# Embedding and item bf16 splits exchanged, embedding preparation pipelined in two halves, index loads merged, and gathers and engine queues reordered

A Trainium2 kernel in raw Bass, reviewed for correctness before it was run.

## The reference

~~~python
import numpy as np
import jax
import jax.numpy as jnp
def _softmax(x, axis=-1):
    return jax.nn.softmax(x, axis=axis)
def _gelu(x):
    return jax.nn.gelu(x, approximate=True)
def _silu(x):
    return jax.nn.silu(x)
def _sigmoid(x):
    return jax.nn.sigmoid(x)
def _layernorm(x, axis=-1, eps=1e-05):
    m = jnp.mean(x, axis=axis, keepdims=True)
    v = jnp.var(x, axis=axis, keepdims=True)
    return (x - m) / jnp.sqrt(v + eps)
def _scatter_add(tgt, idx, src, axis=0):
    return tgt.at[idx].add(src)
def _segment_sum(src, seg, n):
    return jax.ops.segment_sum(src, seg, n)
kernel_name = 'mk_rec_standalone_d1_rec_r8_42060e'
def setup_inputs(seed: int=0):
    np.random.seed(seed)
    _w = jnp.asarray
    def _rec_inputs():
        import jax
        import jax.numpy as jnp
        _rk = jax.random.key(seed)
        r_users = jax.random.randint(jax.random.fold_in(_rk, 1), (1024,), 2, 9997, jnp.int32)
        r_items = jax.random.randint(jax.random.fold_in(_rk, 2), (1024,), 23, 99925, jnp.int32)
        return (r_users, r_items)
    r_users, r_items = _rec_inputs()
    def _L0_rec_setup():
        import jax, jax.numpy as jnp
        import numpy as np
        NUM_USERS = 1250
        NUM_ITEMS = 12500
        EMBED_DIM = 64
        BATCH = 512
        key = jax.random.key(seed)
        k1, k2, k3, k4, k5 = jax.random.split(key, 5)
        user_emb = jax.random.normal(k1, (NUM_USERS, EMBED_DIM), dtype=jnp.float32)
        item_emb = jax.random.normal(k2, (NUM_ITEMS, EMBED_DIM), dtype=jnp.float32)
        social_weight = jax.random.normal(k3, (NUM_USERS, NUM_USERS), dtype=jnp.float32)
        users = jax.random.randint(k4, (BATCH,), 0, NUM_USERS, dtype=jnp.int64)
        items = jax.random.randint(k5, (BATCH,), 0, NUM_ITEMS, dtype=jnp.int64)
        return {'user_emb': user_emb, 'item_emb': item_emb, 'social_weight': social_weight, 'users': users, 'items': items}
    _L0_rec_all = _L0_rec_setup()
    _L0_rec_in = {k: v for k, v in _L0_rec_all.items() if k in ('user_emb', 'item_emb', 'social_weight')}
    del _L0_rec_all
    return {'r_users': r_users, 'r_items': r_items, 'L0_rec_user_emb': _L0_rec_in['user_emb'], 'L0_rec_item_emb': _L0_rec_in['item_emb'], 'L0_rec_social_weight': _L0_rec_in['social_weight']}
def reference(r_users, r_items, L0_rec_user_emb, L0_rec_item_emb, L0_rec_social_weight):
    import jax
    import jax.numpy as jnp
    def _L0_rec_ref(user_emb, item_emb, social_weight, users, items):
        import jax, jax.numpy as jnp
        import numpy as np
        NUM_USERS = 1250
        NUM_ITEMS = 12500
        EMBED_DIM = 64
        BATCH = 512
        bu = user_emb[users]
        bi = item_emb[items]
        pos = jnp.sum(bu * bi, axis=-1)
        social_scores = jnp.einsum('bd,ud->bu', bi, user_emb)
        bw = social_weight[users]
        social_influence = jnp.sum(bw * social_scores, axis=-1)
        return pos + social_influence
    y = _L0_rec_ref(L0_rec_user_emb, L0_rec_item_emb, L0_rec_social_weight, r_users, r_items)
    return y
_drawn_inputs = setup_inputs
def setup_inputs(seed=0):
    import zlib
    import numpy as np
    out = dict(_drawn_inputs(seed))
    spreads = {}
    factors = {}
    for name, (base, spread) in spreads.items():
        noise = np.random.default_rng([zlib.crc32(name.encode()), seed]).standard_normal(out[name].shape)
        drawn = base * np.exp(spread * noise) if base else spread * noise
        out[name] = jnp.asarray(drawn.astype(out[name].dtype))
    for name, factor in factors.items():
        out[name] = (out[name] * factor).astype(out[name].dtype)
    return out
~~~

## The kernel before

This version passed the check below.

~~~python
import concourse.bass as bass
from concourse import mybir
from contextlib import ExitStack
def build_rec_scores(nc, users, items, user_emb, item_emb, user_rows, out):
    fp32, bf16, i32, u32 = mybir.dt.float32, mybir.dt.bfloat16, mybir.dt.int32, mybir.dt.uint32
    ALU = mybir.AluOpType
    P = 128
    BATCH = users.shape[0]
    USERS, DIM = user_emb.shape
    ITEMS = item_emb.shape[0]
    WIDTH = USERS + DIM
    TILES = BATCH // P
    FULL = USERS // P
    REST = USERS - FULL * P
    BLOCKS = FULL + 1
    HALF = BLOCKS // 2
    HALF_COLS = HALF * P
    BANK = 512
    CHUNKS = [(c, min(BANK, WIDTH - c)) for c in range(0, WIDTH, BANK)]
    ctx = ExitStack()
    with ctx:
        def sb(name, shape, dt):
            return ctx.enter_context(nc.sbuf_tensor(name, shape, dt))
        def sem(name):
            return ctx.enter_context(nc.semaphore(name))
        raw_idx = sb("raw_idx", [P, 2, TILES], i32)
        wrap = sb("wrap", [P, 2, TILES], fp32)
        wrapped = sb("wrapped", [P, 2, TILES], fp32)
        idx = sb("idx", [P, 2, TILES], i32)
        ones = sb("ones", [P, P], bf16)
        ident = sb("ident", [P, P], bf16)
        emb = sb("emb", [P, BLOCKS, DIM], fp32)
        emb_rest = sb("emb_rest", [P, BLOCKS, DIM], fp32)
        emb_parts = sb("emb_parts", [P, BLOCKS, 5, DIM], bf16)
        moving = sb("moving", [P, 3, WIDTH], bf16)
        item = sb("item", [P, TILES, DIM], fp32)
        item_rest = sb("item_rest", [P, TILES, DIM], fp32)
        item_parts = sb("item_parts", [P, TILES, 3, DIM], bf16)
        item_t = sb("item_t", [P, TILES, 2, P], bf16)
        rows = sb("rows", [P, TILES, WIDTH], fp32)
        prod = sb("prod", [P, WIDTH], fp32)
        res = sb("res", [P, TILES], fp32)
        scores = [ctx.enter_context(nc.psum_tensor(f"scores{i}", [P, len(CHUNKS) * BANK], fp32)) for i in range(2)]
        turn = ctx.enter_context(nc.psum_tensor("turn", [P, 2 * BANK], fp32))
        turn_banks = turn[:, :].bitcast(bf16).rearrange("p (a c) -> p a c", a=2)
        emb_turn = [s[:, 0:2 * BANK].bitcast(bf16).rearrange("p (a c) -> p a c", a=2) for s in scores] + [turn_banks]
        STACKS = (1, 3, 0)
        items_in = sem("items_in")
        users_in = sem("users_in")
        tail_zeroed = sem("tail_zeroed")
        emb_in = sem("emb_in")
        emb_tail_in = sem("emb_tail_in")
        wrap_done = sem("wrap_done")
        wrapped_done = sem("wrapped_done")
        items_ready = sem("items_ready")
        users_ready = sem("users_ready")
        ones_ready = sem("ones_ready")
        ident_ready = sem("ident_ready")
        ext_ready = sem("ext_ready")
        emb_hi = sem("emb_hi")
        emb_r = sem("emb_r")
        emb_mid = sem("emb_mid")
        emb_lo = sem("emb_lo")
        emb_turned = sem("emb_turned")
        moved_act = sem("moved_act")
        moved_dve = sem("moved_dve")
        item_in = [sem(f"item_in{t}") for t in range(TILES)]
        rows_in = [sem(f"rows_in{t}") for t in range(TILES)]
        item_hi = sem("item_hi")
        item_r = sem("item_r")
        item_mid = sem("item_mid")
        item_lo = sem("item_lo")
        item_turned = sem("item_turned")
        item_ready = sem("item_ready")
        scored = sem("scored")
        tile_done = sem("tile_done")
        out_done = sem("out_done")
        block = ctx.enter_context(nc.Block())
        @block.sync
        def _(sp):
            sp.dma_start(raw_idx[:, 0, :], items.rearrange("(p t) -> p t", t=TILES)).then_inc(items_in, 16)
            sp.dma_start(emb[:, 0:FULL, :],
                         user_emb[0:FULL * P, :].rearrange("(k p) d -> p k d", p=P)).then_inc(emb_in, 16)
            sp.wait_ge(tail_zeroed, 1)
            sp.dma_start(emb[0:REST, FULL, :], user_emb[FULL * P:USERS, :]).then_inc(emb_tail_in, 16)
            sp.wait_ge(tile_done, TILES)
            sp.dma_start(out.rearrange("(p t) -> p t", t=TILES), res[:, :]).then_inc(out_done, 16)
            sp.wait_ge(out_done, 16)
        @block.gpsimd
        def _(pool):
            nc.gpsimd.memset(ones[:, :], 1.0).then_inc(ones_ready, 1)
            pool.wait_ge(ones_ready, 1)
            nc.gpsimd.affine_select(out=ident[:, :], in_=ones[:, :], pattern=[[-1, P]], compare_op=ALU.is_equal,
                                    fill=0.0, base=0, channel_multiplier=1).then_inc(ident_ready, 1)
            for t in range(TILES):
                if t == 0:
                    pool.wait_ge(items_ready, 1)
                nc.gpsimd.indirect_dma_start(item[:, t, :], None, item_emb,
                                             bass.IndirectOffsetOnAxis(idx[:, 0, t:t + 1].bitcast(u32), 0)
                                             ).then_inc(item_in[t], 16)
                if t == 0:
                    pool.wait_ge(users_ready, 1)
                nc.gpsimd.indirect_dma_start(rows[:, t, :], None, user_rows,
                                             bass.IndirectOffsetOnAxis(idx[:, 1, t:t + 1].bitcast(u32), 0)
                                             ).then_inc(rows_in[t], 16)
        @block.tensor
        def _(pe):
            pe.wait_ge(ident_ready, 1)
            pe.wait_ge(emb_lo, 1)
            for s in range(3):
                for a in range(2):
                    for k in range(a * HALF, (a + 1) * HALF):
                        n = P if k < FULL else REST
                        c = (k - a * HALF) * P
                        stack = emb_parts[0:n, k, STACKS[s]:STACKS[s] + 2, :].rearrange("p a d -> p (a d)")
                        last = nc.tensor.transpose(emb_turn[s][:, a, c:c + n], stack, ident[0:n, 0:n])
                    last.then_inc(emb_turned, 1)
            def turn_item(t):
                pe.wait_ge(item_lo, t + 1)
                if t < 2:
                    pe.wait_ge(moved_act, 3)
                    pe.wait_ge(moved_dve, 3)
                else:
                    pe.wait_ge(item_ready, t - 1)
                for a in range(2):
                    last = nc.tensor.transpose(turn_banks[:, t % 2, a * P:(a + 1) * P],
                                               item_parts[:, t, a:a + 2, :].rearrange("p a d -> p (a d)"),
                                               ident[:, :])
                last.then_inc(item_turned, 1)
            turn_item(0)
            pe.wait_ge(ext_ready, 2)
            for t in range(TILES):
                if t + 1 < TILES:
                    turn_item(t + 1)
                pe.wait_ge(item_ready, t + 1)
                if t >= 2:
                    pe.wait_ge(tile_done, t - 1)
                for s, w in enumerate((0, 0, 1)):
                    for lo, n in CHUNKS:
                        if s == 1:
                            n = min(n, USERS - lo)
                        last = nc.tensor.matmul(scores[t % 2][:, lo:lo + n], item_t[:, t, w, :],
                                                moving[:, s, lo:lo + n], start=(s == 0), stop=(s == 2))
                last.then_inc(scored, 1)
        @block.scalar
        def _(act):
            act.dma_start(raw_idx[:, 1, :], users.rearrange("(p t) -> p t", t=TILES)).then_inc(users_in, 16)
            act.wait_ge(emb_in, 16)
            act.wait_ge(emb_tail_in, 16)
            nc.scalar.copy(emb_parts[:, :, 1, :], emb[:, :, :]).then_inc(emb_hi, 1)
            act.wait_ge(emb_hi, 1)
            nc.scalar.copy(emb_parts[:, :, 2, :], emb_parts[:, :, 1, :]).then_inc(emb_hi, 1)
            act.wait_ge(emb_r, 1)
            nc.scalar.copy(emb_parts[:, :, 3, :], emb_rest[:, :, :]).then_inc(emb_mid, 1)
            act.wait_ge(emb_mid, 1)
            nc.scalar.copy(emb_parts[:, :, 4, :], emb_parts[:, :, 3, :]).then_inc(emb_mid, 1)
            for s in range(3):
                act.wait_ge(emb_turned, 2 * s + 1)
                nc.scalar.copy(moving[:, s, 0:HALF_COLS], emb_turn[s][:, 0, 0:HALF_COLS]).then_inc(moved_act, 1)
            for t in range(TILES):
                act.wait_ge(item_in[t], 16)
                nc.scalar.copy(item_parts[:, t, 1, :], item[:, t, :]).then_inc(item_hi, 1)
                act.wait_ge(item_r, t + 1)
                nc.scalar.copy(item_parts[:, t, 0, :], item_rest[:, t, :]).then_inc(item_mid, 1)
                act.wait_ge(item_turned, t + 1)
                nc.scalar.copy(item_t[:, t, :, :].rearrange("p a b -> p (a b)"),
                               turn_banks[:, t % 2, 0:2 * P]).then_inc(item_ready, 1)
        @block.vector
        def _(dve):
            nc.vector.memset(emb[(REST // 32) * 32:P, FULL, :], 0.0).then_inc(tail_zeroed, 1)
            for w, n, arrived, ready in ((0, ITEMS, items_in, items_ready), (1, USERS, users_in, users_ready)):
                dve.wait_ge(arrived, 16)
                nc.vector.tensor_scalar(wrap[:, w, :], raw_idx[:, w, :], 0.0, float(n), ALU.is_lt, ALU.mult
                                        ).then_inc(wrap_done, 1)
                dve.wait_ge(wrap_done, w + 1)
                nc.vector.tensor_tensor(wrapped[:, w, :], raw_idx[:, w, :], wrap[:, w, :], ALU.add
                                        ).then_inc(wrapped_done, 1)
                dve.wait_ge(wrapped_done, w + 1)
                nc.vector.tensor_scalar(idx[:, w, :], wrapped[:, w, :], 0.0, float(n - 1), ALU.max, ALU.min
                                        ).then_inc(ready, 1)
            dve.wait_ge(ident_ready, 1)
            nc.vector.tensor_tensor(moving[:, 0, USERS:WIDTH], ident[:, 0:DIM], ident[:, DIM:P], ALU.add
                                    ).then_inc(ext_ready, 1)
            nc.vector.tensor_copy(moving[:, 2, USERS:WIDTH], ident[:, DIM:P]).then_inc(ext_ready, 1)
            dve.wait_ge(emb_hi, 1)
            nc.vector.tensor_tensor(emb_rest[:, :, :], emb[:, :, :], emb_parts[:, :, 1, :], ALU.subtract
                                    ).then_inc(emb_r, 1)
            dve.wait_ge(emb_r, 1)
            dve.wait_ge(emb_hi, 2)
            dve.wait_ge(emb_mid, 2)
            nc.vector.tensor_tensor(emb_parts[:, :, 0, :], emb_rest[:, :, :], emb_parts[:, :, 3, :], ALU.subtract
                                    ).then_inc(emb_lo, 1)
            for s in range(3):
                dve.wait_ge(emb_turned, 2 * s + 2)
                nc.vector.tensor_copy(moving[:, s, HALF_COLS:USERS], emb_turn[s][:, 1, 0:USERS - HALF_COLS]
                                      ).then_inc(moved_dve, 1)
            def split_item(t):
                dve.wait_ge(item_hi, t + 1)
                nc.vector.tensor_tensor(item_rest[:, t, :], item[:, t, :], item_parts[:, t, 1, :], ALU.subtract
                                        ).then_inc(item_r, 1)
                dve.wait_ge(item_r, t + 1)
                dve.wait_ge(item_mid, t + 1)
                nc.vector.tensor_tensor(item_parts[:, t, 2, :], item_rest[:, t, :], item_parts[:, t, 0, :],
                                        ALU.subtract).then_inc(item_lo, 1)
            split_item(0)
            split_item(1)
            for t in range(TILES):
                if t + 2 < TILES:
                    split_item(t + 2)
                dve.wait_ge(scored, t + 1)
                dve.wait_ge(rows_in[t], 16)
                if t:
                    dve.wait_ge(tile_done, t)
                nc.vector.tensor_tensor_reduce(out=prod[:, :], in0=scores[t % 2][:, 0:WIDTH], in1=rows[:, t, :],
                                               scale=1.0, scalar=0.0, op0=ALU.mult, op1=ALU.add,
                                               accum_out=res[:, t:t + 1]).then_inc(tile_done, 1)
def kernel(r_users, r_items, L0_rec_user_emb, L0_rec_item_emb, L0_rec_social_weight):
    import numpy as _np
    import concourse.bacc as _bacc
    from concourse import mybir as _mybir
    from concourse.bass_utils import run_bass_kernel_spmd as _run
    nc = _bacc.Bacc("TRN2", target_bir_lowering=False, num_devices=1)
    user_rows = _np.concatenate([L0_rec_social_weight, L0_rec_user_emb], axis=1)
    arrays, args = {}, []
    for name, a in (("users", r_users), ("items", r_items), ("user_emb", L0_rec_user_emb),
                    ("item_emb", L0_rec_item_emb), ("user_rows", user_rows)):
        a = _np.ascontiguousarray(a)
        arrays[name] = a
        args.append(nc.dram_tensor(name, a.shape, _mybir.dt.from_np(a.dtype), kind="ExternalInput").ap())
    args.append(nc.dram_tensor("out", (r_users.shape[0],), _mybir.dt.float32, kind="ExternalOutput").ap())
    build_rec_scores(nc, *args)
    r = _run(nc, [arrays], core_ids=[0])
    return r.results[0]["out"]
~~~

## The change

The three-pass bf16 product now keeps only two stacked forms of the large user table, (mid, hi) and (hi, lo). The duplicated stacks (hi, hi), (mid, mid) and (lo, hi) move to the small per-tile item operand, so there are fewer embedding transposes and PSUM unloads. The embedding table is loaded, split, transposed and unloaded in two halves so that the engines overlap. Both id vectors arrive in one DMA, item gathers run one tile ahead of row gathers, and an early ScalarE copy is meant to take the activation table load off the critical path.

~~~diff
--- before.py
+++ after.py
@@ -1,12 +1,12 @@
 import concourse.bass as bass
 from concourse import mybir
 from contextlib import ExitStack
-def build_rec_scores(nc, users, items, user_emb, item_emb, user_rows, out):
+def build_rec_scores(nc, ids, user_emb, item_emb, user_rows, out):
     fp32, bf16, i32, u32 = mybir.dt.float32, mybir.dt.bfloat16, mybir.dt.int32, mybir.dt.uint32
     ALU = mybir.AluOpType
     P = 128
-    BATCH = users.shape[0]
+    BATCH = ids.shape[1]
     USERS, DIM = user_emb.shape
     ITEMS = item_emb.shape[0]
     WIDTH = USERS + DIM
     TILES = BATCH // P
@@ -16,8 +16,9 @@
     HALF = BLOCKS // 2
     HALF_COLS = HALF * P
     BANK = 512
     CHUNKS = [(c, min(BANK, WIDTH - c)) for c in range(0, WIDTH, BANK)]
+    assert BATCH == TILES * P and BLOCKS == 2 * HALF and 2 * DIM == P
     ctx = ExitStack()
     with ctx:
         def sb(name, shape, dt):
             return ctx.enter_context(nc.sbuf_tensor(name, shape, dt))
@@ -27,29 +28,30 @@
         wrap = sb("wrap", [P, 2, TILES], fp32)
         wrapped = sb("wrapped", [P, 2, TILES], fp32)
         idx = sb("idx", [P, 2, TILES], i32)
         ones = sb("ones", [P, P], bf16)
+        warm = sb("warm", [P, 1], bf16)
         ident = sb("ident", [P, P], bf16)
         emb = sb("emb", [P, BLOCKS, DIM], fp32)
         emb_rest = sb("emb_rest", [P, BLOCKS, DIM], fp32)
-        emb_parts = sb("emb_parts", [P, BLOCKS, 5, DIM], bf16)
-        moving = sb("moving", [P, 3, WIDTH], bf16)
+        emb_parts = sb("emb_parts", [P, BLOCKS, 3, DIM], bf16)
+        moving = sb("moving", [P, 2, WIDTH], bf16)
         item = sb("item", [P, TILES, DIM], fp32)
         item_rest = sb("item_rest", [P, TILES, DIM], fp32)
-        item_parts = sb("item_parts", [P, TILES, 3, DIM], bf16)
-        item_t = sb("item_t", [P, TILES, 2, P], bf16)
+        item_parts = sb("item_parts", [P, TILES, 5, DIM], bf16)
+        item_t = sb("item_t", [P, TILES, 3, P], bf16)
         rows = sb("rows", [P, TILES, WIDTH], fp32)
         prod = sb("prod", [P, WIDTH], fp32)
         res = sb("res", [P, TILES], fp32)
         scores = [ctx.enter_context(nc.psum_tensor(f"scores{i}", [P, len(CHUNKS) * BANK], fp32)) for i in range(2)]
         turn = ctx.enter_context(nc.psum_tensor("turn", [P, 2 * BANK], fp32))
-        turn_banks = turn[:, :].bitcast(bf16).rearrange("p (a c) -> p a c", a=2)
-        emb_turn = [s[:, 0:2 * BANK].bitcast(bf16).rearrange("p (a c) -> p a c", a=2) for s in scores] + [turn_banks]
+        item_turn = turn[:, :].bitcast(bf16).rearrange("p (a c) -> p a c", a=2)
+        emb_turn = [s[:, 0:2 * BANK].bitcast(bf16).rearrange("p (a c) -> p a c", a=2) for s in scores]
         STACKS = (1, 3, 0)
-        items_in = sem("items_in")
-        users_in = sem("users_in")
+        PASSES = (0, 0, 1)
+        ids_in = sem("ids_in")
         tail_zeroed = sem("tail_zeroed")
-        emb_in = sem("emb_in")
+        emb_in = [sem(f"emb_in{a}") for a in range(2)]
         emb_tail_in = sem("emb_tail_in")
         wrap_done = sem("wrap_done")
         wrapped_done = sem("wrapped_done")
         items_ready = sem("items_ready")
@@ -61,10 +63,10 @@
         emb_r = sem("emb_r")
         emb_mid = sem("emb_mid")
         emb_lo = sem("emb_lo")
         emb_turned = sem("emb_turned")
-        moved_act = sem("moved_act")
-        moved_dve = sem("moved_dve")
+        moved_first = sem("moved_first")
+        moved_second = sem("moved_second")
         item_in = [sem(f"item_in{t}") for t in range(TILES)]
         rows_in = [sem(f"rows_in{t}") for t in range(TILES)]
         item_hi = sem("item_hi")
         item_r = sem("item_r")
@@ -75,15 +77,20 @@
         scored = sem("scored")
         tile_done = sem("tile_done")
         out_done = sem("out_done")
         block = ctx.enter_context(nc.Block())
+        def half(a):
+            return slice(a * HALF, (a + 1) * HALF)
+        def half_cols(a):
+            return slice(a * HALF_COLS, min((a + 1) * HALF_COLS, USERS))
+        def load_emb_half(eng, a):
+            lo, hi = a * HALF, min((a + 1) * HALF, FULL)
+            eng.dma_start(emb[:, lo:hi, :],
+                          user_emb[lo * P:hi * P, :].rearrange("(k p) d -> p k d", p=P)).then_inc(emb_in[a], 16)
         @block.sync
         def _(sp):
-            sp.dma_start(raw_idx[:, 0, :], items.rearrange("(p t) -> p t", t=TILES)).then_inc(items_in, 16)
-            sp.dma_start(emb[:, 0:FULL, :],
-                         user_emb[0:FULL * P, :].rearrange("(k p) d -> p k d", p=P)).then_inc(emb_in, 16)
-            sp.wait_ge(tail_zeroed, 1)
-            sp.dma_start(emb[0:REST, FULL, :], user_emb[FULL * P:USERS, :]).then_inc(emb_tail_in, 16)
+            sp.dma_start(raw_idx[:, :, :], ids.rearrange("w (p t) -> p w t", t=TILES)).then_inc(ids_in, 16)
+            load_emb_half(sp, 1)
             sp.wait_ge(tile_done, TILES)
             sp.dma_start(out.rearrange("(p t) -> p t", t=TILES), res[:, :]).then_inc(out_done, 16)
             sp.wait_ge(out_done, 16)
         @block.gpsimd
@@ -91,119 +98,140 @@
             nc.gpsimd.memset(ones[:, :], 1.0).then_inc(ones_ready, 1)
             pool.wait_ge(ones_ready, 1)
             nc.gpsimd.affine_select(out=ident[:, :], in_=ones[:, :], pattern=[[-1, P]], compare_op=ALU.is_equal,
                                     fill=0.0, base=0, channel_multiplier=1).then_inc(ident_ready, 1)
-            for t in range(TILES):
-                if t == 0:
-                    pool.wait_ge(items_ready, 1)
+            def gather_items(t):
                 nc.gpsimd.indirect_dma_start(item[:, t, :], None, item_emb,
                                              bass.IndirectOffsetOnAxis(idx[:, 0, t:t + 1].bitcast(u32), 0)
                                              ).then_inc(item_in[t], 16)
-                if t == 0:
-                    pool.wait_ge(users_ready, 1)
+            def gather_rows(t):
                 nc.gpsimd.indirect_dma_start(rows[:, t, :], None, user_rows,
                                              bass.IndirectOffsetOnAxis(idx[:, 1, t:t + 1].bitcast(u32), 0)
                                              ).then_inc(rows_in[t], 16)
+            pool.wait_ge(items_ready, 1)
+            gather_items(0)
+            pool.wait_ge(users_ready, 1)
+            gather_rows(0)
+            gather_items(1)
+            for t in range(1, TILES):
+                if t + 1 < TILES:
+                    gather_items(t + 1)
+                gather_rows(t)
         @block.tensor
         def _(pe):
             pe.wait_ge(ident_ready, 1)
-            pe.wait_ge(emb_lo, 1)
-            for s in range(3):
-                for a in range(2):
+            def turn_emb(a):
+                pe.wait_ge(emb_lo, a + 1)
+                for s in range(2):
                     for k in range(a * HALF, (a + 1) * HALF):
                         n = P if k < FULL else REST
                         c = (k - a * HALF) * P
-                        stack = emb_parts[0:n, k, STACKS[s]:STACKS[s] + 2, :].rearrange("p a d -> p (a d)")
-                        last = nc.tensor.transpose(emb_turn[s][:, a, c:c + n], stack, ident[0:n, 0:n])
+                        last = nc.tensor.transpose(emb_turn[s][:, a, c:c + n],
+                                                   emb_parts[0:n, k, s:s + 2, :].rearrange("p a d -> p (a d)"),
+                                                   ident[0:n, 0:n])
                     last.then_inc(emb_turned, 1)
             def turn_item(t):
                 pe.wait_ge(item_lo, t + 1)
-                if t < 2:
-                    pe.wait_ge(moved_act, 3)
-                    pe.wait_ge(moved_dve, 3)
-                else:
+                if t >= 2:
                     pe.wait_ge(item_ready, t - 1)
-                for a in range(2):
-                    last = nc.tensor.transpose(turn_banks[:, t % 2, a * P:(a + 1) * P],
-                                               item_parts[:, t, a:a + 2, :].rearrange("p a d -> p (a d)"),
+                for j, s in enumerate(STACKS):
+                    last = nc.tensor.transpose(item_turn[:, t % 2, j * P:(j + 1) * P],
+                                               item_parts[:, t, s:s + 2, :].rearrange("p a d -> p (a d)"),
                                                ident[:, :])
                 last.then_inc(item_turned, 1)
+            turn_emb(0)
             turn_item(0)
+            turn_emb(1)
+            pe.wait_ge(moved_first, 2)
+            pe.wait_ge(moved_second, 2)
             pe.wait_ge(ext_ready, 2)
             for t in range(TILES):
-                if t + 1 < TILES:
-                    turn_item(t + 1)
                 pe.wait_ge(item_ready, t + 1)
                 if t >= 2:
                     pe.wait_ge(tile_done, t - 1)
-                for s, w in enumerate((0, 0, 1)):
+                for j, s in enumerate(PASSES):
                     for lo, n in CHUNKS:
-                        if s == 1:
-                            n = min(n, USERS - lo)
-                        last = nc.tensor.matmul(scores[t % 2][:, lo:lo + n], item_t[:, t, w, :],
-                                                moving[:, s, lo:lo + n], start=(s == 0), stop=(s == 2))
+                        last = nc.tensor.matmul(scores[t % 2][:, lo:lo + n], item_t[:, t, j, :],
+                                                moving[:, s, lo:lo + n], start=(j == 0), stop=(j == 2))
                 last.then_inc(scored, 1)
+                if t + 1 < TILES:
+                    turn_item(t + 1)
         @block.scalar
         def _(act):
-            act.dma_start(raw_idx[:, 1, :], users.rearrange("(p t) -> p t", t=TILES)).then_inc(users_in, 16)
-            act.wait_ge(emb_in, 16)
-            act.wait_ge(emb_tail_in, 16)
-            nc.scalar.copy(emb_parts[:, :, 1, :], emb[:, :, :]).then_inc(emb_hi, 1)
-            act.wait_ge(emb_hi, 1)
-            nc.scalar.copy(emb_parts[:, :, 2, :], emb_parts[:, :, 1, :]).then_inc(emb_hi, 1)
-            act.wait_ge(emb_r, 1)
-            nc.scalar.copy(emb_parts[:, :, 3, :], emb_rest[:, :, :]).then_inc(emb_mid, 1)
-            act.wait_ge(emb_mid, 1)
-            nc.scalar.copy(emb_parts[:, :, 4, :], emb_parts[:, :, 3, :]).then_inc(emb_mid, 1)
-            for s in range(3):
-                act.wait_ge(emb_turned, 2 * s + 1)
-                nc.scalar.copy(moving[:, s, 0:HALF_COLS], emb_turn[s][:, 0, 0:HALF_COLS]).then_inc(moved_act, 1)
-            for t in range(TILES):
+            load_emb_half(act, 0)
+            act.wait_ge(tail_zeroed, 1)
+            act.dma_start(emb[0:REST, FULL, :], user_emb[FULL * P:USERS, :]).then_inc(emb_tail_in, 16)
+            act.wait_ge(ones_ready, 1)
+            nc.scalar.copy(warm[:, :], ones[:, 0:1])
+            for a in range(2):
+                act.wait_ge(emb_in[a], 16)
+                if a == 1:
+                    act.wait_ge(emb_tail_in, 16)
+                nc.scalar.copy(emb_parts[:, half(a), 1, :], emb[:, half(a), :]).then_inc(emb_hi, 1)
+            for a in range(2):
+                act.wait_ge(emb_r, a + 1)
+                nc.scalar.copy(emb_parts[:, half(a), 0, :], emb_rest[:, half(a), :]).then_inc(emb_mid, 1)
+            def both(ap):
+                return ap[:, None, :].broadcast_to([P, 2, DIM])
+            def split_item(t):
                 act.wait_ge(item_in[t], 16)
-                nc.scalar.copy(item_parts[:, t, 1, :], item[:, t, :]).then_inc(item_hi, 1)
+                nc.scalar.copy(item_parts[:, t, 1:3, :], both(item[:, t, :])).then_inc(item_hi, 1)
                 act.wait_ge(item_r, t + 1)
-                nc.scalar.copy(item_parts[:, t, 0, :], item_rest[:, t, :]).then_inc(item_mid, 1)
+                nc.scalar.copy(item_parts[:, t, 3:5, :], both(item_rest[:, t, :])).then_inc(item_mid, 1)
+            def unload_item(t):
                 act.wait_ge(item_turned, t + 1)
                 nc.scalar.copy(item_t[:, t, :, :].rearrange("p a b -> p (a b)"),
-                               turn_banks[:, t % 2, 0:2 * P]).then_inc(item_ready, 1)
+                               item_turn[:, t % 2, 0:3 * P]).then_inc(item_ready, 1)
+            split_item(0)
+            for a in range(2):
+                act.wait_ge(emb_turned, 2 * a + 1)
+                cols = half_cols(a)
+                nc.scalar.copy(moving[:, 0, cols], emb_turn[0][:, a, 0:cols.stop - cols.start]).then_inc(moved_first, 1)
+                if a == 0:
+                    unload_item(0)
+            for t in range(1, TILES):
+                split_item(t)
+                unload_item(t)
         @block.vector
         def _(dve):
             nc.vector.memset(emb[(REST // 32) * 32:P, FULL, :], 0.0).then_inc(tail_zeroed, 1)
-            for w, n, arrived, ready in ((0, ITEMS, items_in, items_ready), (1, USERS, users_in, users_ready)):
-                dve.wait_ge(arrived, 16)
+            dve.wait_ge(ids_in, 16)
+            for w, n in enumerate((ITEMS, USERS)):
                 nc.vector.tensor_scalar(wrap[:, w, :], raw_idx[:, w, :], 0.0, float(n), ALU.is_lt, ALU.mult
                                         ).then_inc(wrap_done, 1)
-                dve.wait_ge(wrap_done, w + 1)
-                nc.vector.tensor_tensor(wrapped[:, w, :], raw_idx[:, w, :], wrap[:, w, :], ALU.add
-                                        ).then_inc(wrapped_done, 1)
-                dve.wait_ge(wrapped_done, w + 1)
+            dve.wait_ge(wrap_done, 2)
+            nc.vector.tensor_tensor(wrapped[:, :, :], raw_idx[:, :, :], wrap[:, :, :], ALU.add
+                                    ).then_inc(wrapped_done, 1)
+            dve.wait_ge(wrapped_done, 1)
+            for w, n, ready in ((0, ITEMS, items_ready), (1, USERS, users_ready)):
                 nc.vector.tensor_scalar(idx[:, w, :], wrapped[:, w, :], 0.0, float(n - 1), ALU.max, ALU.min
                                         ).then_inc(ready, 1)
             dve.wait_ge(ident_ready, 1)
-            nc.vector.tensor_tensor(moving[:, 0, USERS:WIDTH], ident[:, 0:DIM], ident[:, DIM:P], ALU.add
-                                    ).then_inc(ext_ready, 1)
-            nc.vector.tensor_copy(moving[:, 2, USERS:WIDTH], ident[:, DIM:P]).then_inc(ext_ready, 1)
-            dve.wait_ge(emb_hi, 1)
-            nc.vector.tensor_tensor(emb_rest[:, :, :], emb[:, :, :], emb_parts[:, :, 1, :], ALU.subtract
-                                    ).then_inc(emb_r, 1)
-            dve.wait_ge(emb_r, 1)
-            dve.wait_ge(emb_hi, 2)
-            dve.wait_ge(emb_mid, 2)
-            nc.vector.tensor_tensor(emb_parts[:, :, 0, :], emb_rest[:, :, :], emb_parts[:, :, 3, :], ALU.subtract
-                                    ).then_inc(emb_lo, 1)
-            for s in range(3):
-                dve.wait_ge(emb_turned, 2 * s + 2)
-                nc.vector.tensor_copy(moving[:, s, HALF_COLS:USERS], emb_turn[s][:, 1, 0:USERS - HALF_COLS]
-                                      ).then_inc(moved_dve, 1)
+            nc.vector.tensor_copy(moving[:, 0, USERS:WIDTH], ident[:, DIM:P]).then_inc(ext_ready, 1)
+            nc.vector.tensor_copy(moving[:, 1, USERS:WIDTH], ident[:, 0:DIM]).then_inc(ext_ready, 1)
+            for a in range(2):
+                dve.wait_ge(emb_hi, a + 1)
+                nc.vector.tensor_tensor(emb_rest[:, half(a), :], emb[:, half(a), :], emb_parts[:, half(a), 1, :],
+                                        ALU.subtract).then_inc(emb_r, 1)
+            for a in range(2):
+                dve.wait_ge(emb_r, a + 1)
+                dve.wait_ge(emb_mid, a + 1)
+                nc.vector.tensor_tensor(emb_parts[:, half(a), 2, :], emb_rest[:, half(a), :],
+                                        emb_parts[:, half(a), 0, :], ALU.subtract).then_inc(emb_lo, 1)
             def split_item(t):
                 dve.wait_ge(item_hi, t + 1)
                 nc.vector.tensor_tensor(item_rest[:, t, :], item[:, t, :], item_parts[:, t, 1, :], ALU.subtract
                                         ).then_inc(item_r, 1)
                 dve.wait_ge(item_r, t + 1)
                 dve.wait_ge(item_mid, t + 1)
-                nc.vector.tensor_tensor(item_parts[:, t, 2, :], item_rest[:, t, :], item_parts[:, t, 0, :],
+                nc.vector.tensor_tensor(item_parts[:, t, 0, :], item_rest[:, t, :], item_parts[:, t, 3, :],
                                         ALU.subtract).then_inc(item_lo, 1)
             split_item(0)
+            for a in range(2):
+                dve.wait_ge(emb_turned, 2 * a + 2)
+                cols = half_cols(a)
+                nc.vector.tensor_copy(moving[:, 1, cols], emb_turn[1][:, a, 0:cols.stop - cols.start]
+                                      ).then_inc(moved_second, 1)
             split_item(1)
             for t in range(TILES):
                 if t + 2 < TILES:
                     split_item(t + 2)
@@ -220,10 +248,11 @@
     from concourse import mybir as _mybir
     from concourse.bass_utils import run_bass_kernel_spmd as _run
     nc = _bacc.Bacc("TRN2", target_bir_lowering=False, num_devices=1)
     user_rows = _np.concatenate([L0_rec_social_weight, L0_rec_user_emb], axis=1)
+    ids = _np.stack([r_items, r_users])
     arrays, args = {}, []
-    for name, a in (("users", r_users), ("items", r_items), ("user_emb", L0_rec_user_emb),
+    for name, a in (("ids", ids), ("user_emb", L0_rec_user_emb),
                     ("item_emb", L0_rec_item_emb), ("user_rows", user_rows)):
         a = _np.ascontiguousarray(a)
         arrays[name] = a
         args.append(nc.dram_tensor(name, a.shape, _mybir.dt.from_np(a.dtype), kind="ExternalInput").ap())
~~~

## The check

The check is the build for the chip, then a run in the instruction-level simulator with its race detector on. The run must end, and the outputs must be finite and agree with the reference within bounds. The ways it can end:

A. it passes
B. a data race: two accesses to the same memory (SBUF, PSUM or DRAM) that nothing orders, a PSUM bank conflict among them
C. a semaphore race: a wait that different increments can meet, or an increment or clear that is not ordered with a wait and can change what the wait sees
D. deadlock or hang: instructions wait on each other for ever, whether the build finds the cycle, the simulator stops, or the run times out
E. NaN or inf turns up in an output or on the way
F. wrong values: finite, but they differ from the reference by more than the check allows
G. a read of memory that was never written or still holds another tile's data, or an access out of bounds
H. the build refuses the kernel: no space, an operand or instruction that the hardware rules do not allow, or a check of the builder such as low-precision accumulation
I. the chip stops the program with an error

## The review, before the run

Sizes: TILES = 8, FULL = 9, REST = 98, BLOCKS = 10, HALF = 5, HALF_COLS = 640, WIDTH = 1314. CHUNKS are 512, 512 and 290. The new assert holds.

**Algebra.** `emb_parts` holds mid, hi, lo at 0, 1, 2, so `moving[0]` = (mid, hi) and `moving[1]` = (hi, lo). `item_parts` holds lo, hi, hi, mid, mid, and `STACKS = (1, 3, 0)` gives (hi,hi), (mid,mid), (lo,hi). With `PASSES = (0, 0, 1)` the sum is hi·mid + hi·hi + mid·mid + mid·hi + lo·hi + hi·lo, the same six terms as before. In the extension columns, `ident[:, DIM:P]` picks the lower half twice (hi, then mid). `ident[:, 0:DIM]` picks lo in the last pass. All three passes now cover all 1314 columns, and both `moving` rows are written there under `ext_ready` 2.

**PSUM.** The two score tensors take three banks each and `turn` takes two, which makes eight.
- `emb_turn[s][:, a]` lies in bank `a` of `scores[s]`. PE increments `emb_turned` in the order (a0,s0), (a0,s1), (a1,s0), (a1,s1). ACT waits for `2 * a + 1` and DVE for `2 * a + 2`, which match s=0 and s=1.
- While PE turns half 1, the readers of half 0 are in other banks.
- The first matmul waits for `moved_first` 2 and `moved_second` 2. Score reuse waits for `tile_done` t-1.
- `turn_item(t)` reuses bank t%2 after `item_ready` t-1, so the unload of tile t-2 has finished. Embedding transposes no longer use `turn`, so dropping the old moved waits there is sound.
- The second half is 4·128 + 98 = 610 columns, exactly 1250 − 640.

**Embedding data.** The memset covers partitions 96–127 of block 9. ACT waits for `tail_zeroed` before the 98-row DMA, then for `emb_in[1]` and `emb_tail_in` before copying half 1. DVE's reads of `emb` follow through `emb_hi`. The lo step waits for `emb_r` and `emb_mid` at a+1, so `emb_lo` a+1 covers all three parts for PE. Concurrent ACT and DVE writes fall in different halves or different parts.

**Items.** `item_hi`, `item_r`, `item_mid` and `item_lo` each rise once per tile from one engine. `item_lo` t+1 implies that both duplicated ACT writes have landed. ACT never reads its own output, so the removed same-engine waits are not needed.

**Deadlock trace.**
- ACT runs hi0, hi1, mid0, mid1, split 0, move 0, unload 0, move 1, then split and unload for each tile.
- DVE runs rest0, rest1, lo0, lo1, split 0, two moves, split 1, then the loop.
- PE runs emb half 0, item 0, emb half 1, then matmul t followed by item t+1.
- DVE at t=0 blocks in split 2 until ACT passes unload 1. That needs PE's `turn_item(1)` after matmul 0, and neither needs `tile_done`.
- At general t, split t+2 needs matmul t, which needs `tile_done` t-1, already produced at trip t-2. There is no cycle.

**Ids and gathers.** `"w (p t) -> p w t"` matches `raw_idx` [128, 2, 8], with items at 0 and users at 1, as in `_np.stack([r_items, r_users])`. `wrap_done` reaches 2 before the merged add, and `wrapped_done` reaches 1 before the clamp. Item gathers are issued as 0, 1, then t+1 up to 7, and row gathers as 0 to 7. Each has its own semaphore, and each ready flag is waited for before the first gather that uses its ids.

**Semaphores.** Every semaphore has a single producer, either one DMA or one in-order engine. Intermediate-value waits on `emb_turned` existed in the version that passed.

**Least trusted.** `both()` uses `ap[:, None, :].broadcast_to([P, 2, DIM])`, a new view form for this kernel. It yields a step-0 middle free dimension on an ACT source, which is a legal operand with partitions still in dim 0. Next is `warm`, at 2 bytes per partition: if allocations were packed without padding, the later fp32 `emb` would start off a 4-byte boundary, which the Trainium skill (SBUF, operand start alignment) says is refused. Normal allocator padding removes this. `warm` itself is read by nothing, and its source is ordered by `ones_ready`.

A: 0.87, B: 0.03, C: 0.01, D: 0.02, E: 0.005, F: 0.015, G: 0.01, H: 0.035, I: 0.005

Forecast: A

## The result

The version passed the check.

## Why

The pass shows that the build accepted the kernel, the race detector found nothing, the run ended and the values agreed. The pass does not name the line that secures each point, so the orderings below are read from the code. Every altered form mentioned is not run.

**Operand exchange.** `moving[0]` stacks (mid, hi) and `moving[1]` stacks (hi, lo). `STACKS = (1, 3, 0)` gives (hi, hi), (mid, mid) and (lo, hi) on the item side. With `PASSES = (0, 0, 1)` the products are the six the earlier version formed: hi·mid, hi·hi, mid·mid, mid·hi, lo·hi, hi·lo.

The extension columns follow the stacks. `ident[:, DIM:P]` selects the lower half, hi then mid, and `ident[:, 0:DIM]` selects lo. Swapping those two slices would give hi and mid again, from the upper half, but hi instead of lo in the last pass.

**Embedding halves in PSUM.** `emb_turn[s][:, a]` is bank `a` of `scores[s]`, so PE fills half 1 in banks nobody is reading. PE raises `emb_turned` in the order (a0,s0), (a0,s1), (a1,s0), (a1,s1). ACT waits `2 * a + 1` and DVE `2 * a + 2`. With a wait of `a + 1` in ACT, the second trip could start at count 2, before half 1 of stack 0 was written.

The first matmul reuses these banks only after `pe.wait_ge(moved_first, 2)` and `pe.wait_ge(moved_second, 2)`.

**Two loads on two queues.** Each half has its own semaphore, `emb_in[a]`. With one shared semaphore, a wait for 16 could be met by the other half's completions. The 98-row tail DMA waits for `tail_zeroed`, since the memset also covers partitions 96 and 97.

**Item banks.** `turn_item(t)` waits for `item_ready` at t-1. From tile 2 on, `turn_item(t)` is called at the end of loop trip t-1, where PE has already passed that trip's `pe.wait_ge(item_ready, t + 1)`, which there means count t. That stronger wait alone protects the bank, so the wait inside `turn_item` is redundant in this order.

**Progress across engines.** In trip t, DVE's split t+2 needs ACT's split t+2, which follows ACT's unload t+1. That needs `turn_item(t+1)`, which follows matmul t. Matmul t needs `tile_done` t-1, which DVE finished in trip t-2.

Splitting four tiles ahead would reach matmul t+2, which needs `tile_done` t+1. Only DVE's current trip can give that, so it would be a cycle. Moving split 2 ahead of DVE's two `moving` copies would also close one, through `moved_second`.

**Build.** The step-0 view from `broadcast_to([P, 2, DIM])` and the 2-byte `warm` tensor were both accepted.

**Not settled.** No times are shown, so nothing above says whether the pipelining or the early ScalarE copy helps. How the allocator placed the tensors after `warm` is not shown either.

## On a chip

The pass gives no timing and does not exercise the silicon; no chip run is shown. One chip-specific hazard can be read off the code: the Trainium skill (PSUM page) says a PE transpose of 2-byte elements writes pairs as whole 4-byte words, and here each transpose writes 128 or 98 columns from an even start, so every pair is an aligned word.

## The review in hindsight

The forecast of a pass was right. The deciding step was the deadlock trace: it listed the program order of ACT, DVE and PE, then followed split t+2 back to a `tile_done` count already produced "at trip t-2". The count of `emb_turned` against `2 * a + 1` and `2 * a + 2` closed the other large risk, and the six-term expansion closed the numerics.

There is one harmless omission and one small weakness. The review says `turn_item(t)` reuses its bank "after `item_ready` t-1", which is true, but does not notice that PE has by then waited for count t in the loop, so the named wait carries nothing. And "Normal allocator padding removes this" about `warm` was assumed, not shown in the code. The build's acceptance agrees with the conclusion without showing its reason.

## What to carry to other kernels

When work is split into halves and several engines each get a new program order, write out the order per engine and follow the deepest look-ahead back to a count that is already produced. Check each intermediate semaphore value against the exact order in which its one producer raises it. Give each DMA in flight its own semaphore: the Trainium skill (DMA page) records two DMAs sharing one semaphore letting a wait pass before the data has landed. When stacked operands change sides, expand the product sum and the selector columns again.
